# A change to a kernel

A Trainium2 kernel in Tile for eight cores. Each change is traced through the code before it is run; then its result is given, and at the end why.

## The inputs

From the reference program:

~~~python
kernel_name = 'mk_adj_resnorm_d2_adj_r2_b83687'
~~~

The reference program's inputs, by name, type and shape, before any split over the cores:

~~~text
x: bfloat16 [16, 512, 128]
adj: bfloat16 [16, 512, 512]
L0_gnn_w_se: bfloat16 [3, 128]
L0_gnn_b_se: bfloat16 [3]
L0_gnn_conv1_w: bfloat16 [128, 128, 1]
L0_gnn_bn1_g: bfloat16 [128]
L0_gnn_bn1_b: bfloat16 [128]
L0_gnn_bn1_m: bfloat16 [128]
L0_gnn_bn1_v: bfloat16 [128]
L0_gnn_conv2_w: bfloat16 [128, 128, 17]
L0_gnn_bn2_g: bfloat16 [128]
L0_gnn_bn2_b: bfloat16 [128]
L0_gnn_bn2_m: bfloat16 [128]
L0_gnn_bn2_v: bfloat16 [128]
L0_gnn_w_msg: bfloat16 [128, 128]
L0_gnn_b_msg: bfloat16 [128]
L0_gnn_w_ih: bfloat16 [384, 256]
L0_gnn_b_ih: bfloat16 [384]
L0_gnn_w_hh: bfloat16 [384, 128]
L0_gnn_b_hh: bfloat16 [384]
L1_gnn_W: bfloat16 [128, 128]
L1_gnn_bW: bfloat16 [128]
L1_gnn_wai: bfloat16 [1, 128]
L1_gnn_bai: bfloat16 [1]
L1_gnn_waj: bfloat16 [1, 128]
L1_gnn_baj: bfloat16 [1]
~~~

## The kernel

This version passes the check below. Parts that the changes do not touch are left out, as marked.

~~~python
import concourse.tile as tile
from concourse import bass, mybir
from concourse.libnrt import ArmIdentity, fabric_of
AF = mybir.ActivationFunctionType
OP = mybir.AluOpType
ET = mybir.EngineType
BF = mybir.dt.bfloat16
I16 = mybir.dt.int16
F32 = mybir.dt.float32
F32R = mybir.dt.float32r
ALL = ("core_a", "core_b", "hbm")
NB, N, D, TAPS, PAD = 2, 512, 128, 17, 8
MASK_NEG, SINK_NEG = -9000000000000000.0, -1000000000.0
def input_shard_spec():
    return {"x": (ALL, None, None), "adj": (ALL, None, None)}
class Bank:
    def __init__(self, shape, dt, name):
        self.shape, self.dt, self.name = shape, dt, name
        self.users, self.ap, self.spare = 0, None, 0
class Step:
    def __init__(self, ways, reads, writes, bias, lag):
        self.tilt, self.hold, self.pick = 0, 0, -1
        self.ways, self.reads, self.writes, self.bias, self.lag = ways, reads, writes, bias, lag
        self.eng, self.cost, self.fn = ways[0]
        self.deps, self.succ = {}, []
        self.banks = [k for k in reads if isinstance(k, Bank)]
class Plan:
    LAT = {("PE", "PE"): 0, ("V", "V"): 127, ("A", "A"): 142, ("G", "G"): 98, ("G", "V"): 80, ("V", "G"): 190, ("V", "A"): 128,
           ("A", "V"): 152, ("A", "G"): 70, ("V", "PE"): 150}
    def __init__(self):
        self.steps, self.seen_w, self.seen_r, self.bias = [], {}, {}, 0
    def add(self, ways, reads=(), writes=(), lag=0):
        s = Step(ways, list(reads), list(writes), self.bias, lag)
        for k in s.reads:
            for w in self.seen_w.get(k, ()):
                s.deps[w] = True
        for k in s.writes:
            for r in self.seen_r.get(k, ()):
                s.deps[r] = True
            if isinstance(k, Bank):
                for w in self.seen_w.get(k, ()):
                    s.deps[w] = True
        for k in s.reads:
            self.seen_r.setdefault(k, []).append(s)
        for k in s.writes:
            if isinstance(k, Bank):
                self.seen_w[k] = [s]
                self.seen_r[k] = []
            else:
                self.seen_w.setdefault(k, []).append(s)
        for k in set(s.reads + s.writes):
            if isinstance(k, Bank):
                k.users += 1
        s.deps.pop(s, None)
        self.steps.append(s)
        return s
    def lat(self, a, b):
        return a.lag + self.LAT.get((a, b), 200 if a == "PE" else 170 if b == "PE" else 140)
# ... lines 59 to 135 left out
    def emit(self, order, alloc):
        for s, w, t, got in order:
            for k, i in got:
                k.ap = alloc(k, i)
            w[2]()
GH = "nmpT{}"
YH = "n{}"
GATE = (0, 0)
ONE_S = (1, 1)
ADD_M = (1, 1)
HALF = (1, 1)
FORM = "AA"
TILT = []
HOLD = []
PICK = []
GATHERS = [[(0, 4)], [(0, 2), (2, 4)]]
def kernel(tc, ins, outs):
    nc = tc.nc
    V, S, T, G = nc.vector, nc.scalar, nc.tensor, nc.gpsimd
    out = outs[0]
    PIECES = 3
    with tc.sbuf_pool(name="const", bufs=1) as cp, tc.psum_pool(name="banks", bufs=1) as pp:
        def const(shape, dt, name):
            return cp.tile(shape, dt, name=name)
        land = const([128, 8, NB, 512], BF, "land")
        with tc.collective(replica_groups=[list(range(8))], shared_outs=[land[:]], sems=PIECES) as cc, \
                tc.manual_schedule():
            body(tc, nc, V, S, T, G, ins, out, const, pp, land, cc)
def body(tc, nc, V, S, T, G, ins, out, const, pp, land, cc):
    idle = const([128, 512], BF, "idle")
    V.memset(idle[:], 0.0)
    ident = const([128, 128], BF, "ident")
    ones = const([128, 128], BF, "ones")
    V.memset(ones[:], 1.0)
    G.affine_select(out=ident[:], in_=ones[:], compare_op=OP.is_equal, fill=0.0, base=0,
                    pattern=[[-1, 128]], channel_multiplier=1)
# ... lines 172 to 182 left out
    WN = const([128, D], BF, "WN")
# ... lines 184 to 189 left out
    def tokens(src):
        return src.rearrange("(h p k) d -> p h k d", h=2, k=2)
    def tiles(dst):
        return dst.rearrange("p (h k) d -> p h k d", h=2)
    def row(q, t, i, name):
        q(out=t[i:i + 1, :], in_=ins["L0_gnn_" + name][None, :])
# ... lines 196 to 213 left out
    V.memset(nhalf[:], -0.5)
    warm = const([128, 4], F32, "warm")
    S.activation(warm[:], nhalf[:], AF.Exp)
    root = const([128, 2], BF, "root")
    V.memset(root[0:64], 0.07177734375 / 64)
    V.memset(root[64:128], ((4e-5 * D) ** 0.5 - 0.07177734375) / 64)
    sinkc = const([128, 1], F32, "sinkc")
    V.memset(sinkc[:], SINK_NEG)
    Wrep = const([128, 96], BF, "Wrep")
    V.memset(Wrep[:], 0.0)
    hpad = const([128, NB, 2, 266], BF, "hpad")
    V.memset(hpad[:, :, :, 0:4], 0.0)
    V.memset(hpad[:, :, :, 260:], 0.0)
    zS = [const([128, 4, 129], BF, f"zS{b}") for b in range(NB)]
    R = [const([96, 512], F32R, f"R{b}") for b in range(NB)]
    L = [const([96, 512], F32R, f"L{b}") for b in range(NB)]
    for b in range(NB):
        V.memset(zS[b][:, :, 128:129], 1.0)
        if not b:
            V.memset(R[b][32:64].bitcast(F32), -1.0)
            V.memset(L[b][0:32].bitcast(F32), -1.0)
    cen = const([128, 128], BF, "cen")
    cenm = const([128, 128], BF, "cenm")
    plan = Plan()
    def dcost(n, x=1.0):
        return 65 + n / 0.96 / x
    def acost(n, aps=0, sb=0):
        return (93 if sb else 51) + 0.833 * n + 93 * aps
    def dve(n, fn, r, w, x=1.0):
        plan.add([("V", dcost(n, x), fn)], r, w)
    def act(n, fn, r, w, aps=0, sb=0):
        plan.add([("A", acost(n, aps, sb), fn)], r, w)
    def pool(cost, fn, r, w, lag=0):
        plan.add([("G", cost, fn)], r, w, lag)
    def pe(n, fn, r, w):
        plan.add([("PE", 0.514 * n, fn)], r, w)
    def evac(n, dst, src, r, w, x=1.0):
        plan.add([("V", dcost(n, x), lambda: V.tensor_copy(dst, src())), ("A", acost(n), lambda: S.copy(dst, src()))], r, w)
    def either(n, fn, r, w, x=1.0):
        plan.add([("V", dcost(n, x), lambda: fn(V)), ("G", (2.2 if x > 1 else 2.4) * n + 30, lambda: fn(G))], r, w)
    def mm(bank, sub, lhsT, rhs, start, stop, n, r):
        pe(n, lambda: T.matmul(sub(bank.ap), lhsT=lhsT, rhs=rhs, start=start, stop=stop, skip_group_check=True),
           r, [bank])
    def load_vc():
        for k, (dst, src) in enumerate(((vC[0:3, :], ins["L0_gnn_b_ih"].rearrange("(g p) -> g p", p=128)),
                                        (vC[3:6, :], ins["L0_gnn_b_hh"].rearrange("(g p) -> g p", p=128)),
                                        (vC[6:7, :], ins["L1_gnn_wai"][:, :]), (vC[7:8, :], ins["L1_gnn_waj"][:, :]),
                                        (vC[8:9, :], ins["L1_gnn_bW"][None, :]), (bab[0:1, 0:1], ins["L1_gnn_bai"][None, :]),
                                        (bab[0:1, 1:2], ins["L1_gnn_baj"][None, :]))):
            pool(500, lambda dst=dst, src=src: G.dma_start(out=dst, in_=src), [], ["vC" if k < 5 else "bab"], 2000)
    def stay_warm():
        for k in range(4):
            p = Bank([128, 512], F32, f"warm{k}")
            p.spare = 2
            mm(p, whole, idle[:, 0:128], idle[:], True, True, 512, ["warm"])
    def warm_up():
        p = Bank([128, 512], F32, "warmps")
        for k in range(4):
            mm(p, whole, idle[:, 0:128], idle[:], True, True, 512, [])
    whole = lambda ap: ap[:]
    xT = [const([128, 512], BF, f"xT{b}") for b in range(NB)]
    msg = [const([128, 4, 128], BF, f"msg{b}") for b in range(NB)]
    wmT = const([128, 128], BF, "wmT")
    def tposes(bank, srcs, r, n=128, k=128):
        def go():
            for i, s in enumerate(srcs):
                T.transpose(bank.ap[:, i] if len(srcs) > 1 else bank.ap[:], s, ident[0:k, 0:k])
        pe(n * len(srcs), go, r, [bank])
    def x_front(b):
        p = Bank([128, 4, 128], BF, f"xTp{b}")
        tposes(p, [xN[:, b, j] for j in range(4)], [f"x{b}"])
        evac(512, xT[b][:], lambda: p.ap[:].rearrange("p j q -> p (j q)"), [p], [f"xT{b}"], 2)
    def wse_prep():
        p = Bank([128, 3], BF, "wsep")
        tposes(p, [wse[:]], ["wse"], 3, 3)
        dve(9, lambda: V.tensor_copy(Wrep[:].rearrange("c (k w) -> c k w", w=32)[:, :, 0:3],
                                     p.ap[:].unsqueeze(1).broadcast_to([128, 3, 3])), [p], ["Wrep"])
    def sim(b):
        p2 = Bank([96, 512], F32, f"SS{b}")
# ... lines 293 to 303 left out
    def wm_prep():
        p = Bank([128, 128], BF, "wmp")
        tposes(p, [wmN[:]], ["wm"])
        evac(128, wmT[:], lambda: p.ap[:], [p], ["wmT"], 2)
    bmb = const([128, 128], BF, "bmb")
    def bm_prep():
        p = Bank([128, 128], F32, "bmp")
        mm(p, whole, ones[:], bmrow[:], True, True, 128, ["bm"])
        evac(128, bmb[:], lambda: p.ap[:], [p], ["bmb"])
    def message(b):
        p = Bank([128, 4, 128], F32, f"msgp{b}")
        def go():
            if not ADD_M[b]:
                T.matmul(p.ap[:], lhsT=ones[:], rhs=bmrow[:].unsqueeze(1).broadcast_to([128, 4, 128]),
                         start=True, stop=False, skip_group_check=True)
            for j in range(4):
                T.matmul(p.ap[:, j], lhsT=xT[b][:, 128 * j:128 * j + 128], rhs=wmT[:], start=(ADD_M[b] and j == 0),
                         stop=(j == 3), skip_group_check=True)
# ... lines 322 to 326 left out
            plan.add([("V", dcost(512, 4), lambda: V.tensor_scalar(msg[b][:], pre[:], 0.0, None, OP.max)),
                      ("A", acost(512, 0, 1), lambda: S.activation(msg[b][:], pre[:], AF.Relu))], [f"pre{b}"], [f"msg{b}"])
# ... lines 329 to 331 left out
                      ("V", dcost(512), lambda: V.tensor_scalar(msg[b][:], p.ap[:], 0.0, None, OP.max))], [p], [f"msg{b}"])
# ... lines 333 to 339 left out
                def go(i=i, pa=pa, h=h):
                    for j in range(4):
                        T.transpose(pa.ap[:, i, j], adjN[:, b, j].rearrange("p (h q k) -> p h k q", h=2, k=2)[:, h, i],
                                    ident[:])
# ... lines 344 to 379 left out
        p1 = Bank([128, 128], BF, "w1p")
# ... lines 381 to 386 left out
            def go(p=pw, k0=k0, kn=kn):
                for k in range(kn):
                    T.matmul(p.ap[:, k], lhsT=c2v[:, k0 + k], rhs=dg2[:], start=(k == 0), stop=True,
                             skip_group_check=True)
# ... lines 391 to 396 left out
    PARTS = [[(0, 256), (256, 512)] if HALF[b] else [(0, 512)] for b in range(NB)]
    def conv(b):
# ... lines 399 to 413 left out
        ue, to = [const([128, 256], F32, f"{nm}{b}") for nm in ("ue", "to")]
# ... lines 415 to 424 left out
        plan.add([("V", dcost(256, 4) + 63, lambda: V.tensor_scalar(ck[:, 0], hp(ve[:]), bi[:, 1:2], 0.0, OP.add, OP.max)),
                  ("A", acost(256, 1, 1), lambda: S.activation(ck[:, 0], hp(ve[:]), AF.Relu, bias=bi[:, 1:2]))],
                 [f"ve{b}", "bi"], every)
        for t, (lo, hi) in enumerate(PARTS[b]):
            conv_part(b, t, lo // 2, hi // 2, mix, t2, vo, ck)
    def conv_part(b, t, lo, hi, mix, t2, vo, ck):
        n = hi - lo
        q = Bank([128, n], F32, f"cs{b}{t}")
        for a in range(9):
            lhsT, key = (wsum[:, a], "wsum") if a < 8 else (w2T[:, 16], "w2T4")
            mm(q, whole, lhsT, mix[:, a + lo:a + hi], a == 0, a == 8, n, [key, f"mix{b}"])
        dve(n + 64, lambda: V.scalar_tensor_tensor(vo[:, lo:hi], q.ap[:], bi[:, 1:2], t2[:, lo:hi], OP.add, OP.add),
            [q, "bi", f"t2{b}"], [f"vo{b}{t}"])
        dst = ck[:, 1, lo // 128:hi // 128]
        src = vo[:, lo:hi].rearrange("d (h p) -> d h p", p=128)
        plan.add([("V", dcost(n, 4), lambda: V.tensor_scalar(dst, src, 0.0, None, OP.max)),
                  ("A", acost(n, 0, 1), lambda: S.activation(dst, src, AF.Relu))], [f"vo{b}{t}"], [f"xcT{b}{t}"])
    wihT = const([128, 2, 3, 128], BF, "wihT")
    whhT = const([128, 3, 128], BF, "whhT")
    WT = const([128, 128], BF, "WT")
    vi = const([128, 1], BF, "vi")
    vj = const([128, 128], BF, "vj")
    vi8 = const([128, 1], BF, "vi8")
    vj8 = const([128, 128], BF, "vj8")
    vj2 = const([128, 128], BF, "vj2")
    C8 = const([128, 1], F32, "C8")
    bWb = const([128, 128], BF, "bWb")
    bWrep = const([128, 128], BF, "bWrep")
    Cc = const([128, 1], F32, "Cc")
    cab = const([128, 2], F32, "cab")
    brz0 = const([128, 2], F32, "brz0")
# ... lines 456 to 458 left out
    def gate_prep():
        for h in range(2):
            p = Bank([128, 3, 128], BF, f"wih{h}")
            tposes(p, [wihN[:, g, 128 * h:128 * h + 128] for g in range(3)], ["wih"])
            evac(384, wihT[:, h], lambda p=p: p.ap[:], [p], [f"wihT{h}"], 2)
        dve(128, lambda: V.tensor_scalar(whhN[:, 2], whhN[:, 2], 0.5, None, OP.mult), ["whh"], ["whhh"], 4)
        p2 = Bank([128, 3, 128], BF, "whhp")
        tposes(p2, [whhN[:, g] for g in range(3)], ["whh", "whhh"])
        evac(384, whhT[:], lambda: p2.ap[:], [p2], ["whhT"], 2)
        p3 = Bank([128, 9], BF, "vCp")
        tposes(p3, [vC[:]], ["vC"], 9, 9)
        dve(9, lambda: V.tensor_copy(cb[:], p3.ap[:]), [p3], ["cb"])
        dve(2, lambda: V.tensor_tensor(brz0[:], cb[:, 0:2], cb[:, 3:5], OP.add), ["cb"], ["brz0"])
        dve(2, lambda: V.tensor_scalar(brz[:], brz0[:], 0.5, None, OP.mult), ["brz0"], ["brz"])
        dve(2, lambda: V.tensor_scalar(bn[:, 1:2], cb[:, 5:6], 0.5, None, OP.mult), ["cb"], ["bn1"])
        dve(2, lambda: V.tensor_tensor(bn[:, 0:1], cb[:, 2:3], bn[:, 1:2], OP.add), ["cb", "bn1"], ["bn0"])
    def attn_prep():
        p = Bank([128, 128], F32, "WTp")
        mm(p, whole, WN[:], cen[:], True, True, 128, ["W", "cen"])
        evac(128, WT[:], lambda: p.ap[:], [p], ["WT"])
        p2 = Bank([128, 2], F32, "vvp")
        mm(p2, whole, WN[:], cb[:, 6:8], True, True, 10, ["W", "cb"])
        if "B" in FORM:
            dve(1, lambda: V.tensor_copy(vi[:], p2.ap[:, 0:1]), [p2], ["vi"])
            dve(128, lambda: V.tensor_copy(vj[:], p2.ap[:, 1:2].broadcast_to([128, 128])), [p2], ["vj"])
        if "A" in FORM:
            dve(1, lambda: V.tensor_scalar(vi8[:], p2.ap[:, 0:1], 0.8, None, OP.mult), [p2], ["vi8"])
            dve(128, lambda: V.tensor_scalar(vj8[:], p2.ap[:, 1:2].broadcast_to([128, 128]), 0.8, None, OP.mult), [p2], ["vj8"])
            dve(128, lambda: V.tensor_scalar(vj2[:], p2.ap[:, 1:2].broadcast_to([128, 128]), 0.2, None, OP.mult), [p2], ["vj2"])
        dve(128, lambda: V.tensor_copy(bWrep[:], cb[:, 8:9].broadcast_to([128, 128])), ["cb"], ["bWrep"])
        p3 = Bank([128, 136], F32, "bWp")
        def go():
            T.matmul(p3.ap[:, 0:128], lhsT=bWrep[:], rhs=cen[:], start=True, stop=True, skip_group_check=True)
            T.matmul(p3.ap[:, 128:130], lhsT=bWrep[:], rhs=cb[:, 6:8], start=False, stop=False, skip_group_check=True)
            T.matmul(p3.ap[:, 128:130], lhsT=ones[:], rhs=bab[:], start=False, stop=True, skip_group_check=True)
        pe(150, go, ["bWrep", "cb", "bab", "cen"], [p3])
        evac(128, bWb[:], lambda: p3.ap[:, 0:128], [p3], ["bWb"])
        dve(2, lambda: V.tensor_copy(cab[:], p3.ap[:, 128:130]), [p3], ["cab"])
        dve(1, lambda: V.tensor_tensor(Cc[:], cab[:, 0:1], cab[:, 1:2], OP.add), ["cab"], ["Cc"])
        if "A" in FORM:
            dve(1, lambda: V.tensor_scalar(C8[:], Cc[:], 0.8, None, OP.mult), ["Cc"], ["C8"])
    x1T = [const([128, 512], BF, f"x1T{b}") for b in range(NB)]
    x1 = [const([128, 4, 128], BF, f"x1{b}") for b in range(NB)]
    SQ = float(D) ** 0.5
    def gru(b):
        tiles_ = [const([128, 512], BF, f"{nm}{b}") for nm in ("tr", "tz", "q", "zm", "w", "n", "e", "x3")]
        if GATE[b]:
            x3 = tiles_[-1]
            plan.add([("V", dcost(512, 4), lambda: V.tensor_scalar(x3[:], xT[b][:], 3.0, None, OP.mult)),
                      ("G", 1452, lambda: G.tensor_scalar(x3[:], xT[b][:], 3.0, None, OP.mult))], [f"xT{b}"], [f"x3{b}"])
        for t, (lo, hi) in enumerate(PARTS[b]):
            gru_part(b, t, lo, hi, *tiles_)
    def gru_part(b, u, lo, hi, tr, tz, q, zm, w, n, e, x3):
        c, N_, B = slice(lo, hi), hi - lo, f"{b}{u}"
        for dst, name, g in ((tr, "r", 0), (tz, "z", 1)):
            p = Bank([128, N_], F32, f"{name}{B}")
            p.spare = 1
            mm(p, whole, wihT[:, 1, g], nmpT[b][:, c], True, False, N_, ["wihT1", f"nmpT{b}"])
            mm(p, whole, whhT[:, g], xT[b][:, c], False, False, N_, ["whhT", f"xT{b}"])
            mm(p, whole, wihT[:, 0, g], xcT[b][:, c], False, True, N_, ["wihT0", f"xcT{B}"])
            act(N_, lambda p=p, dst=dst, g=g: S.activation(dst[:, c], p.ap[:], AF.Tanh, scale=0.5, bias=brz[:, g:g + 1]),
                [p, "brz"], [f"t{name}{B}"], 1)
        pg = Bank([128, N_], F32, f"ghn{B}")
        pg.spare = 1
        mm(pg, whole, whhT[:, 2], xT[b][:, c], True, True, N_, ["whhT", f"xT{b}", GH.format(b)])
        dve(N_ + 64, lambda: V.scalar_tensor_tensor(q[:, c], pg.ap[:], bn[:, 1:2], tr[:, c], OP.add, OP.mult),
            [f"tr{B}", pg, "bn1"], [f"q{B}"])
        more = GATE[b]
        if not more:
            dve(N_, lambda: V.tensor_scalar(zm[:, c], tz[:, c], -1.0, None, OP.add), [f"tz{B}"], [f"zm{B}"], 4)
            dve(N_, lambda: V.scalar_tensor_tensor(w[:, c], tz[:, c], 3.0, xT[b][:, c], OP.add, OP.mult),
                [f"tz{B}", f"xT{b}"], [f"wx{B}"])
            terms = [(w, f"wx{B}", cen), (e, f"e{B}", cenm)]
        else:
            plan.add([("V", dcost(N_, 2), lambda: V.tensor_tensor(w[:, c], tz[:, c], xT[b][:, c], OP.mult)),
                      ("G", 1107 * N_ / 512, lambda: G.tensor_tensor(w[:, c], tz[:, c], xT[b][:, c], OP.mult))],
                     [f"tz{B}", f"xT{b}"], [f"wx{B}"])
            zm, terms = tz, [(x3, f"x3{b}", cen), (w, f"wx{B}", cen), (n, f"n{B}", cen), (e, f"e{B}", cenm)]
        pi = Bank([128, N_], F32, f"gin{B}")
        pi.spare = 1
        mm(pi, whole, wihT[:, 1, 2], nmpT[b][:, c], True, False, N_, ["wihT1", f"nmpT{b}", GH.format(b)])
        mm(pi, whole, whhT[:, 2], xT[b][:, c], False, False, N_, ["whhT", f"xT{b}"])
        mm(pi, whole, wihT[:, 0, 2], xcT[b][:, c], False, False, N_, ["wihT0", f"xcT{B}"])
        mm(pi, whole, ident[:], q[:, c], False, True, N_, [f"q{B}"])
        act(N_, lambda: S.activation(n[:, c], pi.ap[:], AF.Tanh, bias=bn[:, 0:1]), [pi, "bn0"], [f"n{B}"], 1)
        dve(N_, lambda: V.tensor_tensor(e[:, c], zm[:, c], n[:, c], OP.mult), [f"tz{B}" if more else f"zm{B}", f"n{B}"], [f"e{B}"], 2)
        for h in range(lo // 256, hi // 256):
            K = f"{b}{h}"
            py = Bank([128, 2, 129], F32, f"y{K}")
            for k, (src, key, wt) in enumerate(terms):
                def go(src=src, wt=wt, k=k, py=py, h=h):
                    for i in range(2):
                        c0 = 256 * h + 128 * i
                        T.matmul(py.ap[:, i, 0:128], lhsT=src[:, c0:c0 + 128], rhs=wt[:], start=(i == 0 and k == 0),
                                 stop=(k == len(terms) - 1), skip_group_check=True)
                    if not k:
                        T.matmul(py.ap[:, :, 128], lhsT=ones[:], rhs=root[:], start=False, stop=True,
                                 skip_group_check=True)
                pe(256 if k else 300, go, [key, "cen", "cenm", YH.format(B)] if k < len(terms) - 1 else [key], [py])
            ss, r = [const([128, 2], F32, f"{nm}{K}") for nm in ("ss", "rb")]
            for i in range(2):
                junk = const([128, 129], BF, f"junk{K}{i}")
                act(129, lambda i=i, junk=junk, ss=ss, py=py: S.activation(junk[:], py.ap[:, i], AF.Square, scale=1 / SQ,
                                                                          accum_out=ss[:, i:i + 1]), [py], [f"ss{K}"], 1)
            pool(664, lambda r=r, ss=ss: G.tensor_tensor(r[:], ss[:], nhalf[:, 0:2], OP.pow), [f"ss{K}"], [f"rb{K}"])
            dve(256, lambda h=h, r=r, py=py: V.tensor_tensor(
                x1[b][:, 2 * h:2 * h + 2], py.ap[:, :, 0:128], r[:].unsqueeze(2).broadcast_to([128, 2, 128]), OP.mult),
                [py, f"rb{K}"], [f"x1{K}"])
            pt = Bank([128, 2, 128], BF, f"x1Tp{K}")
            tposes(pt, [x1[b][:, 2 * h + i] for i in range(2)], [f"x1{K}"])
            evac(256, x1T[b][:, 256 * h:256 * h + 256], lambda pt=pt: pt.ap[:].rearrange("p a b -> p (a b)"), [pt],
                 [f"x1T{b}{h}"], 2)
    negm = [const([128, 4, N], BF, f"negm{b}") for b in range(NB)]
    yo = [land[:, 0, b].rearrange("p (j d) -> p j d", j=4) for b in range(NB)]
    def mask(b):
        for j in range(4):
            plan.add([("G", 1880, lambda j=j: G.tensor_scalar(negm[b][:, j], adjN[:, b, j], 0.0, MASK_NEG, OP.is_le, OP.mult)),
                      ("V", dcost(512, 4), lambda j=j: V.tensor_scalar(negm[b][:, j], adjN[:, b, j], 0.0, MASK_NEG,
                                                                       OP.is_le, OP.mult))], [f"adj{b}"], [f"ng{b}{j}"])
    def attn(b):
        form = FORM[b]
        vjx, vix, cx, kj, ki, kc = (vj, vi, Cc, "vj", "vi", "Cc") if form == "B" else (vj8, vi8, C8, "vj8", "vi8", "C8")
        X1T = [f"x1T{b}0", f"x1T{b}1"]
        def natural(sub, lhsT, r, start, stop):
            for h in range(2):
                mm(sub, lambda ap, h=h: ap[:, 256 * h:256 * h + 256], lhsT,
                   x1T[b][:, 256 * h:256 * h + 256].rearrange("d (k p) -> d p k", k=2), start and not h, stop, 256,
                   r + ([f"x1T{b}{h}"] if start else X1T))
        ajb = Bank([128, 512], F32, f"ajb{b}")
        natural(ajb, vjx[:], [kj], True, True)
        ajS = const([128, 512], BF, f"ajS{b}")
        if form == "A":
            evac(512, ajS[:], lambda: ajb.ap[:], [ajb], [f"ajS{b}"])
        pai = Bank([128, 4], F32, f"ai{b}")
        def go():
            for j in range(4):
                T.matmul(pai.ap[:, j:j + 1], lhsT=x1T[b][:, 128 * j:128 * j + 128], rhs=vix[:], start=(j == 0),
                         stop=(j == 3), skip_group_check=True)
        pe(200, go, [ki] + X1T, [pai])
        ai = const([128, 4], F32, f"aiS{b}")
        dve(66, lambda: V.tensor_scalar(ai[:], pai.ap[:], cx[:], None, OP.add), [pai, kc], [f"ai{b}"])
        for h in range(2):
            pz = Bank([128, 2, 128], F32, f"zz{b}{h}")
            def goz(pz=pz, h=h):
                for j in range(2):
                    c0 = 256 * h + 128 * j
                    T.matmul(pz.ap[:, j], lhsT=x1T[b][:, c0:c0 + 128], rhs=WT[:], start=(j == 0),
                             stop=(j == 1), skip_group_check=True)
            pe(256, goz, ["WT", f"x1T{b}{h}"], [pz])
            dve(256, lambda pz=pz, h=h: V.tensor_tensor(zS[b][:, 2 * h:2 * h + 2, 0:128], pz.ap[:],
                                                        bWb[:].unsqueeze(1).broadcast_to([128, 2, 128]), OP.add),
                [pz, "bWb"], [f"zS{b}"])
        for h in range(2):
            K = f"{b}{h}"
            mx, u, m0, M, b1, b2, sk, den, ss, rb = [
                const([128, 2], F32, f"{nm}{K}") for nm in
                ("mx", "u", "m0", "M", "b1", "b2", "sk", "den", "ssb", "rrb")]
            ws = [const([128, 512], F32, f"w{K}{i}") for i in range(2)]
            prs = [const([128, 512], BF, f"pr{K}{i}") for i in range(2)]
            a2 = ai[:, 2 * h:2 * h + 2]
            if form == "B":
                for i in range(2):
                    dve(530, lambda i=i, ws=ws, mx=mx, h=h: V.tensor_tensor_reduce(
                        ws[i][:], ajb.ap[:], negm[b][:, 2 * h + i], scale=1.0, scalar=-3e38, op0=OP.add, op1=OP.max,
                        accum_out=mx[:, i:i + 1]), [ajb, f"ng{b}{2 * h + i}"], [f"mx{K}", f"w{K}{i}"])
                dve(8, lambda u=u, mx=mx, a2=a2: V.tensor_tensor(u[:], mx[:], a2, OP.add), [f"mx{K}", f"ai{b}"], [f"u{K}"])
                dve(8, lambda u=u, m0=m0: V.scalar_tensor_tensor(m0[:], u[:], 0.2, u[:], OP.mult, OP.max), [f"u{K}"], [f"m0{K}"])
                dve(8, lambda M=M, m0=m0: V.tensor_scalar(M[:], m0[:], SINK_NEG, None, OP.max), [f"m0{K}"], [f"M{K}"])
                dve(8, lambda b1=b1, a2=a2, M=M: V.tensor_tensor(b1[:], a2, M[:], OP.subtract), [f"M{K}", f"ai{b}"], [f"b1{K}"])
                dve(8, lambda b2=b2, a2=a2, M=M: V.scalar_tensor_tensor(b2[:], a2, 0.2, M[:], OP.mult, OP.subtract),
                    [f"M{K}", f"ai{b}"], [f"b2{K}"])
                act(2, lambda sk=sk, M=M: S.activation(sk[:], M[:], AF.Exp, bias=sinkc[:], scale=-1.0), [f"M{K}"], [f"sk{K}"])
                for i in range(2):
                    p1, p2 = [const([128, 512], BF, f"{nm}{K}{i}") for nm in ("p1", "p2")]
                    act(512, lambda p1=p1, w=ws[i], b1=b1, i=i: S.activation(p1[:], w[:], AF.Exp, bias=b1[:, i:i + 1]),
                        [f"w{K}{i}", f"b1{K}"], [f"p1{K}{i}"], 1, 1)
                    act(512, lambda p2=p2, w=ws[i], b2=b2, i=i: S.activation(p2[:], w[:], AF.Exp, bias=b2[:, i:i + 1], scale=0.2),
                        [f"w{K}{i}", f"b2{K}"], [f"p2{K}{i}"], 1, 1)
                    plan.add([("V", dcost(512, 2), lambda p1=p1, p2=p2, pr=prs[i]: V.tensor_tensor(pr[:], p1[:], p2[:], OP.max)),
                              ("G", 1107, lambda p1=p1, p2=p2, pr=prs[i]: G.tensor_tensor(
                                  pr[:].bitcast(I16), p1[:].bitcast(I16), p2[:].bitcast(I16), OP.max))],
                             [f"p1{K}{i}", f"p2{K}{i}"], [f"pr{K}{i}"])
            else:
                for i in range(2):
                    j = 2 * h + i
                    rl = const([128, 512], BF, f"rl{K}{i}")
                    plan.add([("V", dcost(512, 4) + 63, lambda rl=rl, j=j: V.tensor_scalar(rl[:], ajS[:], ai[:, j:j + 1], 0.0, OP.add, OP.max)),
                              ("A", acost(512, 1, 1), lambda rl=rl, j=j: S.activation(rl[:], ajS[:], AF.Relu, bias=ai[:, j:j + 1])),
                              ("G", 1961, lambda rl=rl, j=j: G.tensor_scalar(rl[:], ajS[:], ai[:, j:j + 1], 0.0, OP.add, OP.max))],
                             [f"ajS{b}", f"ai{b}"], [f"rl{K}{i}"])
                    pm = Bank([128, 512], F32, f"pm{K}{i}")
                    pm.spare = 1
                    mm(pm, whole, ident[:], negm[b][:, j], True, False, 512, [f"ng{b}{j}"] + X1T)
                    natural(pm, vj2[:], ["vj2"], False, True)
                    dve(524, lambda i=i, ws=ws, mx=mx, rl=rl, pm=pm: V.tensor_tensor_reduce(
                        ws[i][:], rl[:], pm.ap[:], scale=-1.0, scalar=-SINK_NEG, op0=OP.add, op1=OP.min,
                        accum_out=mx[:, i:i + 1]), [f"rl{K}{i}", pm], [f"mx{K}{i}", f"w{K}{i}"])
                    act(512, lambda i=i, ws=ws, mx=mx, pr=prs[i]: S.activation(pr[:], ws[i][:], AF.Exp, scale=-1.0,
                                                                               bias=mx[:, i:i + 1]),
                        [f"w{K}{i}", f"mx{K}{i}"], [f"pr{K}{i}"], 1, 1)
                act(2, lambda sk=sk, mx=mx: S.activation(sk[:], mx[:], AF.Exp, bias=sinkc[:]), [f"mx{K}0", f"mx{K}1"], [f"sk{K}"], 1, 1)
            po = Bank([128, 2, 129], F32, f"po{K}")
            pt = Bank([128, 2, 4, 128], BF, f"pt{K}")
            y = const([128, 2, 129], F32, f"y2{K}")
            for i in range(2):
                def gop(pr=prs[i], pt=pt, i=i):
                    for jm in range(4):
                        T.transpose(pt.ap[:, i, jm], pr[:].rearrange("p (h q k) -> p h k q", h=2, k=2)[:, jm // 2, jm % 2], ident[:])
                pe(512, gop, [f"pr{K}{i}"], [pt])
                pT = const([128, 4, 128], BF, f"pT{K}{i}")
                evac(512, pT[:], lambda pt=pt, i=i: pt.ap[:, i], [pt], [f"pT{K}{i}"], 2)
                def gov(pT=pT, po=po, i=i):
                    for jm in range(4):
                        T.matmul(po.ap[:, i], lhsT=pT[:, jm], rhs=zS[b][:, jm], start=(i == 0 and jm == 0),
                                 stop=(jm == 3), skip_group_check=True)
                pe(516, gov, [f"pT{K}{i}", f"zS{b}"], [po])
            dve(8, lambda den=den, po=po, sk=sk: V.tensor_tensor(den[:], po.ap[:, :, 128], sk[:], OP.add),
                [po, f"sk{K}"], [f"den{K}"])
            dve(8, lambda den=den, y=y: V.tensor_scalar(y[:, :, 128], den[:], (1e-5 * D) ** 0.5, None, OP.mult),
                [f"den{K}"], [f"dd{K}"])
            for i in range(2):
                j = 2 * h + i
                dve(190, lambda y=y, i=i, j=j, po=po, den=den: V.scalar_tensor_tensor(
                    y[:, i, 0:128], x1[b][:, j], den[:, i:i + 1], po.ap[:, i, 0:128], OP.mult, OP.add),
                    [po, f"den{K}", f"x1{K}"], [f"y2{K}{i}"])
                junk = const([128, 129], F32, f"junkb{K}{i}")
                plan.add([("A", acost(129, 1, 1), lambda y=y, i=i, ss=ss, junk=junk: S.activation(
                               junk[:], y[:, i], AF.Square, scale=1 / SQ, accum_out=ss[:, i:i + 1])),
                          ("V", dcost(137), lambda y=y, i=i, ss=ss, junk=junk: V.tensor_tensor_reduce(
                               junk[:], y[:, i], y[:, i], scale=1.0 / D, scalar=0.0, op0=OP.mult, op1=OP.add,
                               accum_out=ss[:, i:i + 1]))], [f"y2{K}{i}", f"dd{K}"], [f"ss2{K}"])
            pool(664, lambda ss=ss, rb=rb: G.tensor_tensor(rb[:], ss[:], nhalf[:, 0:2], OP.pow), [f"ss2{K}"], [f"rrb{K}"])
            plan.add([(e, c, lambda y=y, rb=rb, h=h, o=o: o.tensor_tensor(
                yo[b][:, 2 * h:2 * h + 2], y[:, :, 0:128], rb[:].unsqueeze(2).broadcast_to([128, 2, 128]), OP.mult))
                for e, c, o in (("V", 337, V), ("G", 640, G))], [f"rrb{K}", f"y2{K}0", f"y2{K}1"], [f"yo{K}"])
        for n, (lo, hi) in enumerate(GATHERS[b]):
            pool(400, lambda n=n, lo=lo, hi=hi: gather(b, lo, hi, n + sum(len(g) for g in GATHERS[:b])),
                 [f"yo{b}{h}" for h in range(2) if lo <= 2 * h < hi], [f"sent{b}{n}"], 2500)
            plan.add([("Q", 728 * (hi - lo), lambda: None)], [f"sent{b}{n}"], [f"stored{b}{n}"])
    def gather(b, lo, hi, piece):
        src = yo[b][:, lo:hi].rearrange("p j d -> p (j d)")
        lnd = land[:, :, b, D * lo:D * hi]
        dst = out.rearrange("(r b) (h p k) d -> b h p r (k d)", b=NB, h=2, k=2)[b]
        fab = fabric_of("TRN2")
        everyone = [ArmIdentity(k, n=128) for k in range(128)]
        by_logical = {a.logical: a for a in everyone}
        sem = cc.sems[piece]
        for arm in tc.SwitchCoreId(engines=[ET.Pool, ET.SP], n=128):
            rank = arm.logical % 8
            base = arm.logical - rank
            r0 = by_logical[base].pa
            mask = lambda a: fab.get_dma_mask(a.pa.rid, int(a.pa.se_id), r0.rid, int(r0.se_id))
            if rank:
                cc.remote_dma(lnd[:, rank], src, remote_sem=sem, pid=r0.pnc,
                              routing_id=r0.rid, dma_engine_mask=mask(arm))
            else:
                inc = sum(bin(mask(by_logical[base + r])).count("1") for r in range(1, 8))
                cc.wait_entry_barrier(synchronizes=[])
                cc.wait_inc(sem, inc, acquire=[lnd[:, 1:]])
                for h in range(lo // 2, hi // 2):
                    nc.sync.dma_start(out=dst[h], in_=land[:, :, b, 256 * h:256 * h + 256])
    warm_up()
    plan.bias = -20000
# ... lines 722 to 725 left out
    plan.bias = 30000
# ... lines 727 to 737 left out
        plan.bias = 30000 * (1 - b)
# ... lines 739 to 743 left out
        plan.bias = 0 * (1 - b)
        mask(b)
        attn(b)
    plan.bias = -90000
# ... lines 748 to 752 left out
    plan.arrv, plan.efv = arrivals, engine_free
    best = plan.order(arrivals, engine_free)
    plan.emit(best[1], lambda k, i: pp.tile(k.shape, k.dt, name=k.name, tag=f"bank{i}"))
    return best
~~~

## The check

Each version is built for the chip and then run in the instruction-level simulator with its race detector on. The run must end, and the outputs must be finite and agree with the reference within bounds. A version can fail by a data race, a semaphore race, a deadlock, NaN or inf, wrong values, a read of memory that it has not written, or a refusal by the build. The simulator fills memory that was never written with NaN and refuses most reads of bytes that still belong to an earlier tile. Tile gives a tile its slot at its first write; tiles of one tag take their slots in the order in which the code first writes them, while other ready work may be reordered; a deadlock over slots is found when the kernel is built. The race detector takes semaphore waits and drains, with what follows from them, as order. Queue order serves between TensorE's matmuls and transposes, except in the row-tile case below; on another engine it does not order a compute instruction's write after an earlier compute instruction's read, whatever the distance. It also counts as data races, when nothing orders them, two engines on one PSUM bank and 32-partition quadrant, reads included; two matmuls from different row tiles of one tiling mode into one bank and quadrant; and two Pool instructions in which different Q7 cores both read or both write the same 16 partitions, the cores being counted from each operand's start partition. A wait on an engine's compute instruction covers its earlier compute instructions. Most reads of SBUF or PSUM bytes last written under another tensor's name are refused, padding included.

## Change 1, to the kernel above

~~~diff
--- before.py
+++ after.py
@@ -26,7 +26,7 @@
         self.banks = [k for k in reads if isinstance(k, Bank)]
 class Plan:
     LAT = {("PE", "PE"): 0, ("V", "V"): 127, ("A", "A"): 142, ("G", "G"): 98, ("G", "V"): 80, ("V", "G"): 190, ("V", "A"): 128,
-           ("A", "V"): 152, ("A", "G"): 70, ("V", "PE"): 150}
+           ("A", "V"): 152, ("A", "G"): 70, ("V", "PE"): 150, ("A", "PE"): 155}
     def __init__(self):
         self.steps, self.seen_w, self.seen_r, self.bias = [], {}, {}, 0
     def add(self, ways, reads=(), writes=(), lag=0):
@@ -214,6 +214,8 @@
     V.memset(nhalf[:], -0.5)
     warm = const([128, 4], F32, "warm")
     S.activation(warm[:], nhalf[:], AF.Exp)
+    share = const([128, 128], BF, "share")
+    V.memset(share[:], 1.0 / 128)
     root = const([128, 2], BF, "root")
     V.memset(root[0:64], 0.07177734375 / 64)
     V.memset(root[64:128], ((4e-5 * D) ** 0.5 - 0.07177734375) / 64)
@@ -225,10 +227,12 @@
     V.memset(hpad[:, :, :, 0:4], 0.0)
     V.memset(hpad[:, :, :, 260:], 0.0)
     zS = [const([128, 4, 129], BF, f"zS{b}") for b in range(NB)]
+    wide = [const([128, 4, N + 1], F32, f"w{b}") for b in range(NB)]
     R = [const([96, 512], F32R, f"R{b}") for b in range(NB)]
     L = [const([96, 512], F32R, f"L{b}") for b in range(NB)]
     for b in range(NB):
         V.memset(zS[b][:, :, 128:129], 1.0)
+        V.memset(wide[b][:, :, 512:513], -SINK_NEG)
         if not b:
             V.memset(R[b][32:64].bitcast(F32), -1.0)
             V.memset(L[b][0:32].bitcast(F32), -1.0)
@@ -478,13 +482,9 @@
         evac(128, WT[:], lambda: p.ap[:], [p], ["WT"])
         p2 = Bank([128, 2], F32, "vvp")
         mm(p2, whole, WN[:], cb[:, 6:8], True, True, 10, ["W", "cb"])
-        if "B" in FORM:
-            dve(1, lambda: V.tensor_copy(vi[:], p2.ap[:, 0:1]), [p2], ["vi"])
-            dve(128, lambda: V.tensor_copy(vj[:], p2.ap[:, 1:2].broadcast_to([128, 128])), [p2], ["vj"])
-        if "A" in FORM:
-            dve(1, lambda: V.tensor_scalar(vi8[:], p2.ap[:, 0:1], 0.8, None, OP.mult), [p2], ["vi8"])
-            dve(128, lambda: V.tensor_scalar(vj8[:], p2.ap[:, 1:2].broadcast_to([128, 128]), 0.8, None, OP.mult), [p2], ["vj8"])
-            dve(128, lambda: V.tensor_scalar(vj2[:], p2.ap[:, 1:2].broadcast_to([128, 128]), 0.2, None, OP.mult), [p2], ["vj2"])
+        dve(1, lambda: V.tensor_scalar(vi8[:], p2.ap[:, 0:1], 0.8, None, OP.mult), [p2], ["vi8"])
+        dve(128, lambda: V.tensor_scalar(vj8[:], p2.ap[:, 1:2].broadcast_to([128, 128]), 0.8, None, OP.mult), [p2], ["vj8"])
+        dve(128, lambda: V.tensor_scalar(vj2[:], p2.ap[:, 1:2].broadcast_to([128, 128]), 0.2, None, OP.mult), [p2], ["vj2"])
         dve(128, lambda: V.tensor_copy(bWrep[:], cb[:, 8:9].broadcast_to([128, 128])), ["cb"], ["bWrep"])
         p3 = Bank([128, 136], F32, "bWp")
         def go():
@@ -495,20 +495,18 @@
         evac(128, bWb[:], lambda: p3.ap[:, 0:128], [p3], ["bWb"])
         dve(2, lambda: V.tensor_copy(cab[:], p3.ap[:, 128:130]), [p3], ["cab"])
         dve(1, lambda: V.tensor_tensor(Cc[:], cab[:, 0:1], cab[:, 1:2], OP.add), ["cab"], ["Cc"])
-        if "A" in FORM:
-            dve(1, lambda: V.tensor_scalar(C8[:], Cc[:], 0.8, None, OP.mult), ["Cc"], ["C8"])
+        dve(1, lambda: V.tensor_scalar(C8[:], Cc[:], 0.8, None, OP.mult), ["Cc"], ["C8"])
     x1T = [const([128, 512], BF, f"x1T{b}") for b in range(NB)]
     x1 = [const([128, 4, 128], BF, f"x1{b}") for b in range(NB)]
     SQ = float(D) ** 0.5
     def gru(b):
-        tiles_ = [const([128, 512], BF, f"{nm}{b}") for nm in ("tr", "tz", "q", "zm", "w", "n", "e", "x3")]
-        if GATE[b]:
-            x3 = tiles_[-1]
-            plan.add([("V", dcost(512, 4), lambda: V.tensor_scalar(x3[:], xT[b][:], 3.0, None, OP.mult)),
-                      ("G", 1452, lambda: G.tensor_scalar(x3[:], xT[b][:], 3.0, None, OP.mult))], [f"xT{b}"], [f"x3{b}"])
+        tiles_ = [const([128, 512], BF, f"{nm}{b}") for nm in ("tr", "tz", "q", "zm", "w", "n", "e", "w0", "x3")]
+        x3 = tiles_[-1]
+        plan.add([("V", dcost(512, 4), lambda: V.tensor_scalar(x3[:], xT[b][:], 3.0, None, OP.mult)),
+                  ("G", 1452, lambda: G.tensor_scalar(x3[:], xT[b][:], 3.0, None, OP.mult))], [f"xT{b}"], [f"x3{b}"])
         for t, (lo, hi) in enumerate(PARTS[b]):
             gru_part(b, t, lo, hi, *tiles_)
-    def gru_part(b, u, lo, hi, tr, tz, q, zm, w, n, e, x3):
+    def gru_part(b, u, lo, hi, tr, tz, q, zm, w, n, e, w0, x3):
         c, N_, B = slice(lo, hi), hi - lo, f"{b}{u}"
         for dst, name, g in ((tr, "r", 0), (tz, "z", 1)):
             p = Bank([128, N_], F32, f"{name}{B}")
@@ -526,8 +524,11 @@
         more = GATE[b]
         if not more:
             dve(N_, lambda: V.tensor_scalar(zm[:, c], tz[:, c], -1.0, None, OP.add), [f"tz{B}"], [f"zm{B}"], 4)
-            dve(N_, lambda: V.scalar_tensor_tensor(w[:, c], tz[:, c], 3.0, xT[b][:, c], OP.add, OP.mult),
-                [f"tz{B}", f"xT{b}"], [f"wx{B}"])
+            def wpool():
+                G.tensor_tensor(w0[:, c], tz[:, c], xT[b][:, c], OP.mult)
+                G.tensor_tensor(w[:, c], w0[:, c], x3[:, c], OP.add)
+            plan.add([("V", dcost(N_ + 64), lambda: V.scalar_tensor_tensor(w[:, c], tz[:, c], 3.0, xT[b][:, c], OP.add, OP.mult)),
+                      ("G", 4.4 * N_ + 100, wpool)], [f"tz{B}", f"xT{b}", f"x3{b}"], [f"wx{B}"])
             terms = [(w, f"wx{B}", cen), (e, f"e{B}", cenm)]
         else:
             plan.add([("V", dcost(N_, 2), lambda: V.tensor_tensor(w[:, c], tz[:, c], xT[b][:, c], OP.mult)),
@@ -541,7 +542,7 @@
         mm(pi, whole, wihT[:, 0, 2], xcT[b][:, c], False, False, N_, ["wihT0", f"xcT{B}"])
         mm(pi, whole, ident[:], q[:, c], False, True, N_, [f"q{B}"])
         act(N_, lambda: S.activation(n[:, c], pi.ap[:], AF.Tanh, bias=bn[:, 0:1]), [pi, "bn0"], [f"n{B}"], 1)
-        dve(N_, lambda: V.tensor_tensor(e[:, c], zm[:, c], n[:, c], OP.mult), [f"tz{B}" if more else f"zm{B}", f"n{B}"], [f"e{B}"], 2)
+        either(N_, lambda o: o.tensor_tensor(e[:, c], zm[:, c], n[:, c], OP.mult), [f"tz{B}" if more else f"zm{B}", f"n{B}"], [f"e{B}"], 2)
         for h in range(lo // 256, hi // 256):
             K = f"{b}{h}"
             py = Bank([128, 2, 129], F32, f"y{K}")
@@ -561,9 +562,12 @@
                 act(129, lambda i=i, junk=junk, ss=ss, py=py: S.activation(junk[:], py.ap[:, i], AF.Square, scale=1 / SQ,
                                                                           accum_out=ss[:, i:i + 1]), [py], [f"ss{K}"], 1)
             pool(664, lambda r=r, ss=ss: G.tensor_tensor(r[:], ss[:], nhalf[:, 0:2], OP.pow), [f"ss{K}"], [f"rb{K}"])
-            dve(256, lambda h=h, r=r, py=py: V.tensor_tensor(
-                x1[b][:, 2 * h:2 * h + 2], py.ap[:, :, 0:128], r[:].unsqueeze(2).broadcast_to([128, 2, 128]), OP.mult),
-                [py, f"rb{K}"], [f"x1{K}"])
+            def onact(h=h, r=r, py=py):
+                for i in range(2):
+                    S.activation(x1[b][:, 2 * h + i], py.ap[:, i, 0:128], AF.Copy, scale=r[:, i:i + 1])
+            plan.add([("V", dcost(256), lambda h=h, r=r, py=py: V.tensor_tensor(
+                          x1[b][:, 2 * h:2 * h + 2], py.ap[:, :, 0:128], r[:].unsqueeze(2).broadcast_to([128, 2, 128]), OP.mult)),
+                      ("A", 2 * acost(128, 1), onact)], [py, f"rb{K}"], [f"x1{K}"])
             pt = Bank([128, 2, 128], BF, f"x1Tp{K}")
             tposes(pt, [x1[b][:, 2 * h + i] for i in range(2)], [f"x1{K}"])
             evac(256, x1T[b][:, 256 * h:256 * h + 256], lambda pt=pt: pt.ap[:].rearrange("p a b -> p (a b)"), [pt],
@@ -576,8 +580,7 @@
                       ("V", dcost(512, 4), lambda j=j: V.tensor_scalar(negm[b][:, j], adjN[:, b, j], 0.0, MASK_NEG,
                                                                        OP.is_le, OP.mult))], [f"adj{b}"], [f"ng{b}{j}"])
     def attn(b):
-        form = FORM[b]
-        vjx, vix, cx, kj, ki, kc = (vj, vi, Cc, "vj", "vi", "Cc") if form == "B" else (vj8, vi8, C8, "vj8", "vi8", "C8")
+        vjx, vix, cx, kj, ki, kc = vj8, vi8, C8, "vj8", "vi8", "C8"
         X1T = [f"x1T{b}0", f"x1T{b}1"]
         def natural(sub, lhsT, r, start, stop):
             for h in range(2):
@@ -587,8 +590,7 @@
         ajb = Bank([128, 512], F32, f"ajb{b}")
         natural(ajb, vjx[:], [kj], True, True)
         ajS = const([128, 512], BF, f"ajS{b}")
-        if form == "A":
-            evac(512, ajS[:], lambda: ajb.ap[:], [ajb], [f"ajS{b}"])
+        evac(512, ajS[:], lambda: ajb.ap[:], [ajb], [f"ajS{b}"])
         pai = Bank([128, 4], F32, f"ai{b}")
         def go():
             for j in range(4):
@@ -604,66 +606,38 @@
                     c0 = 256 * h + 128 * j
                     T.matmul(pz.ap[:, j], lhsT=x1T[b][:, c0:c0 + 128], rhs=WT[:], start=(j == 0),
                              stop=(j == 1), skip_group_check=True)
-            pe(256, goz, ["WT", f"x1T{b}{h}"], [pz])
-            dve(256, lambda pz=pz, h=h: V.tensor_tensor(zS[b][:, 2 * h:2 * h + 2, 0:128], pz.ap[:],
-                                                        bWb[:].unsqueeze(1).broadcast_to([128, 2, 128]), OP.add),
-                [pz, "bWb"], [f"zS{b}"])
+                T.matmul(pz.ap[:], lhsT=share[:], rhs=bWb[:].unsqueeze(1).broadcast_to([128, 2, 128]), start=False,
+                         stop=True, skip_group_check=True)
+            pe(512, goz, ["WT", "bWb", f"x1T{b}{h}"], [pz])
+            evac(256, zS[b][:, 2 * h:2 * h + 2, 0:128], lambda pz=pz: pz.ap[:], [pz], [f"zS{b}"])
         for h in range(2):
             K = f"{b}{h}"
-            mx, u, m0, M, b1, b2, sk, den, ss, rb = [
-                const([128, 2], F32, f"{nm}{K}") for nm in
-                ("mx", "u", "m0", "M", "b1", "b2", "sk", "den", "ssb", "rrb")]
-            ws = [const([128, 512], F32, f"w{K}{i}") for i in range(2)]
-            prs = [const([128, 512], BF, f"pr{K}{i}") for i in range(2)]
-            a2 = ai[:, 2 * h:2 * h + 2]
-            if form == "B":
-                for i in range(2):
-                    dve(530, lambda i=i, ws=ws, mx=mx, h=h: V.tensor_tensor_reduce(
-                        ws[i][:], ajb.ap[:], negm[b][:, 2 * h + i], scale=1.0, scalar=-3e38, op0=OP.add, op1=OP.max,
-                        accum_out=mx[:, i:i + 1]), [ajb, f"ng{b}{2 * h + i}"], [f"mx{K}", f"w{K}{i}"])
-                dve(8, lambda u=u, mx=mx, a2=a2: V.tensor_tensor(u[:], mx[:], a2, OP.add), [f"mx{K}", f"ai{b}"], [f"u{K}"])
-                dve(8, lambda u=u, m0=m0: V.scalar_tensor_tensor(m0[:], u[:], 0.2, u[:], OP.mult, OP.max), [f"u{K}"], [f"m0{K}"])
-                dve(8, lambda M=M, m0=m0: V.tensor_scalar(M[:], m0[:], SINK_NEG, None, OP.max), [f"m0{K}"], [f"M{K}"])
-                dve(8, lambda b1=b1, a2=a2, M=M: V.tensor_tensor(b1[:], a2, M[:], OP.subtract), [f"M{K}", f"ai{b}"], [f"b1{K}"])
-                dve(8, lambda b2=b2, a2=a2, M=M: V.scalar_tensor_tensor(b2[:], a2, 0.2, M[:], OP.mult, OP.subtract),
-                    [f"M{K}", f"ai{b}"], [f"b2{K}"])
-                act(2, lambda sk=sk, M=M: S.activation(sk[:], M[:], AF.Exp, bias=sinkc[:], scale=-1.0), [f"M{K}"], [f"sk{K}"])
-                for i in range(2):
-                    p1, p2 = [const([128, 512], BF, f"{nm}{K}{i}") for nm in ("p1", "p2")]
-                    act(512, lambda p1=p1, w=ws[i], b1=b1, i=i: S.activation(p1[:], w[:], AF.Exp, bias=b1[:, i:i + 1]),
-                        [f"w{K}{i}", f"b1{K}"], [f"p1{K}{i}"], 1, 1)
-                    act(512, lambda p2=p2, w=ws[i], b2=b2, i=i: S.activation(p2[:], w[:], AF.Exp, bias=b2[:, i:i + 1], scale=0.2),
-                        [f"w{K}{i}", f"b2{K}"], [f"p2{K}{i}"], 1, 1)
-                    plan.add([("V", dcost(512, 2), lambda p1=p1, p2=p2, pr=prs[i]: V.tensor_tensor(pr[:], p1[:], p2[:], OP.max)),
-                              ("G", 1107, lambda p1=p1, p2=p2, pr=prs[i]: G.tensor_tensor(
-                                  pr[:].bitcast(I16), p1[:].bitcast(I16), p2[:].bitcast(I16), OP.max))],
-                             [f"p1{K}{i}", f"p2{K}{i}"], [f"pr{K}{i}"])
-            else:
-                for i in range(2):
-                    j = 2 * h + i
-                    rl = const([128, 512], BF, f"rl{K}{i}")
-                    plan.add([("V", dcost(512, 4) + 63, lambda rl=rl, j=j: V.tensor_scalar(rl[:], ajS[:], ai[:, j:j + 1], 0.0, OP.add, OP.max)),
-                              ("A", acost(512, 1, 1), lambda rl=rl, j=j: S.activation(rl[:], ajS[:], AF.Relu, bias=ai[:, j:j + 1])),
-                              ("G", 1961, lambda rl=rl, j=j: G.tensor_scalar(rl[:], ajS[:], ai[:, j:j + 1], 0.0, OP.add, OP.max))],
-                             [f"ajS{b}", f"ai{b}"], [f"rl{K}{i}"])
-                    pm = Bank([128, 512], F32, f"pm{K}{i}")
-                    pm.spare = 1
-                    mm(pm, whole, ident[:], negm[b][:, j], True, False, 512, [f"ng{b}{j}"] + X1T)
-                    natural(pm, vj2[:], ["vj2"], False, True)
-                    dve(524, lambda i=i, ws=ws, mx=mx, rl=rl, pm=pm: V.tensor_tensor_reduce(
-                        ws[i][:], rl[:], pm.ap[:], scale=-1.0, scalar=-SINK_NEG, op0=OP.add, op1=OP.min,
-                        accum_out=mx[:, i:i + 1]), [f"rl{K}{i}", pm], [f"mx{K}{i}", f"w{K}{i}"])
-                    act(512, lambda i=i, ws=ws, mx=mx, pr=prs[i]: S.activation(pr[:], ws[i][:], AF.Exp, scale=-1.0,
-                                                                               bias=mx[:, i:i + 1]),
-                        [f"w{K}{i}", f"mx{K}{i}"], [f"pr{K}{i}"], 1, 1)
-                act(2, lambda sk=sk, mx=mx: S.activation(sk[:], mx[:], AF.Exp, bias=sinkc[:]), [f"mx{K}0", f"mx{K}1"], [f"sk{K}"], 1, 1)
+            mx, den, ss, rb = [const([128, 2], F32, f"{nm}{K}") for nm in ("mx", "den", "ssb", "rrb")]
+            ws, sk = wide[b][:, 2 * h:2 * h + 2], const([128, 2, 514], BF, f"pr{K}")
+            for i in range(2):
+                j = 2 * h + i
+                rl = const([128, 512], BF, f"rl{K}{i}")
+                plan.add([("V", dcost(512, 4) + 63, lambda rl=rl, j=j: V.tensor_scalar(rl[:], ajS[:], ai[:, j:j + 1], 0.0, OP.add, OP.max)),
+                          ("A", acost(512, 1, 1), lambda rl=rl, j=j: S.activation(rl[:], ajS[:], AF.Relu, bias=ai[:, j:j + 1])),
+                          ("G", 1961, lambda rl=rl, j=j: G.tensor_scalar(rl[:], ajS[:], ai[:, j:j + 1], 0.0, OP.add, OP.max))],
+                         [f"ajS{b}", f"ai{b}"], [f"rl{K}{i}"])
+                pm = Bank([128, 512], F32, f"pm{K}{i}")
+                pm.spare = 1
+                mm(pm, whole, ident[:], negm[b][:, j], True, False, 512, [f"ng{b}{j}"] + X1T)
+                natural(pm, vj2[:], ["vj2"], False, True)
+                dve(524, lambda i=i, ws=ws, mx=mx, rl=rl, pm=pm: V.tensor_tensor_reduce(
+                    ws[:, i, 0:512], rl[:], pm.ap[:], scale=-1.0, scalar=-SINK_NEG, op0=OP.add, op1=OP.min,
+                    accum_out=mx[:, i:i + 1]), [f"rl{K}{i}", pm], [f"mx{K}{i}", f"w{K}{i}"])
+                act(512, lambda i=i, ws=ws, mx=mx, sk=sk: S.activation(sk[:, i, 0:513], ws[:, i], AF.Exp, scale=-1.0,
+                                                                           bias=mx[:, i:i + 1]),
+                    [f"w{K}{i}", f"mx{K}{i}"], [f"pr{K}{i}"], 1, 1)
             po = Bank([128, 2, 129], F32, f"po{K}")
             pt = Bank([128, 2, 4, 128], BF, f"pt{K}")
             y = const([128, 2, 129], F32, f"y2{K}")
             for i in range(2):
-                def gop(pr=prs[i], pt=pt, i=i):
+                def gop(pr=sk[:, i, 0:512], pt=pt, i=i):
                     for jm in range(4):
-                        T.transpose(pt.ap[:, i, jm], pr[:].rearrange("p (h q k) -> p h k q", h=2, k=2)[:, jm // 2, jm % 2], ident[:])
+                        T.transpose(pt.ap[:, i, jm], pr.rearrange("p (h q k) -> p h k q", h=2, k=2)[:, jm // 2, jm % 2], ident[:])
                 pe(512, gop, [f"pr{K}{i}"], [pt])
                 pT = const([128, 4, 128], BF, f"pT{K}{i}")
                 evac(512, pT[:], lambda pt=pt, i=i: pt.ap[:, i], [pt], [f"pT{K}{i}"], 2)
@@ -672,8 +646,8 @@
                         T.matmul(po.ap[:, i], lhsT=pT[:, jm], rhs=zS[b][:, jm], start=(i == 0 and jm == 0),
                                  stop=(jm == 3), skip_group_check=True)
                 pe(516, gov, [f"pT{K}{i}", f"zS{b}"], [po])
-            dve(8, lambda den=den, po=po, sk=sk: V.tensor_tensor(den[:], po.ap[:, :, 128], sk[:], OP.add),
-                [po, f"sk{K}"], [f"den{K}"])
+            dve(8, lambda den=den, po=po, sk=sk: V.tensor_tensor(den[:], po.ap[:, :, 128], sk[:, :, 512], OP.add),
+                [po, f"pr{K}0", f"pr{K}1"], [f"den{K}"])
             dve(8, lambda den=den, y=y: V.tensor_scalar(y[:, :, 128], den[:], (1e-5 * D) ** 0.5, None, OP.mult),
                 [f"den{K}"], [f"dd{K}"])
             for i in range(2):
@@ -688,9 +662,13 @@
                                junk[:], y[:, i], y[:, i], scale=1.0 / D, scalar=0.0, op0=OP.mult, op1=OP.add,
                                accum_out=ss[:, i:i + 1]))], [f"y2{K}{i}", f"dd{K}"], [f"ss2{K}"])
             pool(664, lambda ss=ss, rb=rb: G.tensor_tensor(rb[:], ss[:], nhalf[:, 0:2], OP.pow), [f"ss2{K}"], [f"rrb{K}"])
+            def yact(y=y, rb=rb, h=h):
+                for i in range(2):
+                    S.activation(yo[b][:, 2 * h + i], y[:, i, 0:128], AF.Copy, scale=rb[:, i:i + 1])
             plan.add([(e, c, lambda y=y, rb=rb, h=h, o=o: o.tensor_tensor(
                 yo[b][:, 2 * h:2 * h + 2], y[:, :, 0:128], rb[:].unsqueeze(2).broadcast_to([128, 2, 128]), OP.mult))
-                for e, c, o in (("V", 337, V), ("G", 640, G))], [f"rrb{K}", f"y2{K}0", f"y2{K}1"], [f"yo{K}"])
+                for e, c, o in (("V", 337, V), ("G", 570, G))] + [("A", 2 * acost(128, 1, 1), yact)],
+                [f"rrb{K}", f"y2{K}0", f"y2{K}1"], [f"yo{K}"])
         for n, (lo, hi) in enumerate(GATHERS[b]):
             pool(400, lambda n=n, lo=lo, hi=hi: gather(b, lo, hi, n + sum(len(g) for g in GATHERS[:b])),
                  [f"yo{b}{h}" for h in range(2) if lo <= 2 * h < hi], [f"sent{b}{n}"], 2500)
~~~

### Trace

1. Hunks in order.
 (a) `LAT` gains `("A", "PE"): 155`, a planner estimate.
 (b) New const `share` [128,128] BF, set to 1/128.
 (c) New list `wide`, [128,4,513] F32, named `f"w{b}"`. Column 512 is set to `-SINK_NEG`.
 (d) `attn_prep` loses its form B branch; vi8, vj8, vj2 and C8 are always made.
 (e) `gru` gets a ninth tile `w0` and makes `x3` for both batches.
 (f) `wx` may run on Pool through `wpool`.
 (g) `e` may run on Pool.
 (h) `x1` may be made by ScalarE.
 (i) `attn` loses form B.
 (j) The bias `bWb` is added to `pz` by a matmul, and `zS` comes from an evacuation.
 (k) `ws` becomes a slice of `wide`; `sk` becomes [128,2,514] BF, holding the probabilities and the sink.
 (l) `den` reads `sk[:, :, 512]`.
 (m) `yo` may be made by ScalarE.

2. Hunk (a). `LAT` only feeds ordering estimates. Dependencies sit in `s.deps`, untouched. `order` is left out, but a changed number alters its choice, not the edges.

3. Hunk (b) with (j). Does the matmul add exactly `bWb`? All 128 rows of `bWb` are equal, because `lhsT=bWrep[:]` has one value per row repeated in every column, so every output partition receives the same sum. `share` holds 1/128 = 2^-7, exact in bf16; 128 equal bf16 products sum to the bias. The first matmul `j == 0` has `start=True`, clears the bank's bits and writes columns 0-127. `j = 1` overwrites columns 128-255, whose bits are clear. The third matmul, with `start=False`, finds the bits set over all 256 columns and adds. The size is 1,024 bytes of a 2,048-byte bank. The Trainium skill's PSUM page gives that per-column overwrite-or-add rule. `bWb` is now in the `pe` reads. The addition closes as correct.

4. Hunk (d) with (i). `FORM = "AA"`, so the retained branch is the one that already ran. `vi` and `vj` have no remaining reader. `[p2]` precedes every vi8/vj8/vj2 read through the plan keys.

5. Hunk (f). `wpool` writes `w0 = tz*xT` and then `w = w0 + x3`, where `x3 = 3*xT`; that equals `(tz+3)*xT`. The second Pool instruction reads the partitions the same Q7 core wrote, and both start at partition 0. Tile adds the wait on the first. The reads list includes `x3{b}`, so x3 has a writer before. All operands are SBUF. The extra bf16 roundings of `w0` and `x3` are small.

6. Hunk (g). `e` on Pool reads `zm` or `tz` and `n`, all SBUF, legal for Pool.

7. Hunks (h) and (m). ScalarE Copy with a `[128,1]` scale slice of `r` or `rb` computes `scale*in`. `py` is fp32 PSUM and `y` is SBUF, both readable by ScalarE; outputs are SBUF. `x1{K}` and `yo{K}` remain the keys read afterwards.

8. Hunk (k), values. Column 512 of `wide` holds 1e9. The activation computes exp(-1e9 + mx), as the old `S.activation(sk[:], mx[:], AF.Exp, bias=sinkc[:])` did with `SINK_NEG`. Output columns 0-512 of each row i are written. Column 513 is never written and no line reads it: `gop` takes `0:512` and `den` takes `512`. The reads of `den` are now `pr{K}0` and `pr{K}1`, so both rows are complete. No stale read arises here.

9. Hunk (k), space. Per partition, `wide` totals 2·4·513·4 = 16,416 bytes against the removed eight `ws` of 2,048, 16,384 bytes. The growth is `w0` plus `share` and a few bytes of padding; small.

10. Hunk (c), names. `wide` gives `const([128, 4, N + 1], F32, f"w{b}")`, names "w0" and "w1". `gru` gives `const([128, 512], BF, f"{nm}{b}")` with `nm` running over `"tr", "tz", "q", "zm", "w", "n", "e", "w0", "x3"`. For b = 0 the tile `w` is named "w0"; for b = 1 it is "w1". The new `w0` tiles are "w00" and "w01" and meet no printed name. The old `ws` were "w000" and similar, and did not meet "w0". Do two tiles called "w0" share a slot?

11. `const` is `return cp.tile(shape, dt, name=name)` in a pool with `bufs=1`. There is no tag argument and no assigned variable, so only the name can tell one const tile from another, unless the builder makes every nameless tag unique. `land`, `idle`, `ident`, `zS0` and dozens more are live at once with `bufs=1`, so their tags cannot be one common tag. The kernel also keeps names apart where two tiles play the same part: `ss` and `ssb`, `rb` and `rrb`, `junk` and `junkb`. The tag therefore follows the name, and "w0" is one slot sized to the larger tile, 8,208 bytes.

12. The life of the slot for b = 0. The first write is `V.memset(wide[b][:, :, 512:513], -SINK_NEG)`, issued during the constant setup before the plan is emitted; it takes the single slot. The release of `wide[0]` waits for all its accessors, the last of which is the activation reading `ws[:, i]` in `attn(0)`, h = 1. The other tile named "w0" has its first write in `gru_part(0, 0, ...)`: `scalar_tensor_tensor(w[:, c], ...)`, or the second instruction of `wpool`. That write needs the slot.

13. Can `attn(0)` finish before `gru(0)` writes `w`? The tensor_tensor_reduce into `ws` reads `pm`, whose matmuls read `x1T0`. `x1T0` comes from `x1`, then `py`, whose terms include `(w, f"wx{B}", cen)`. So the accessors of `wide[0]` depend on `wx00` and `wx01`, which wait for the slot that `wide[0]` holds. The same cycle exists for b = 1 with "w1", since `GATE = (0, 0)` puts both batches on the same branch.

14. Does the engine choice or `order` escape it? Either engine for `wx` writes the same `w` tile, and plan edges force `wx` before `py` in every order. The memset comes earlier than both. The cycle is independent of the schedule.

15. Remaining names. `sk` is "pr{K}", that is "pr00" to "pr11"; the former "pr{K}{i}" are gone. `share`, `x30` and `x31` stand alone in the printed lines. `wide` would also be overwritten in address only if slots were handed over early, but the release rule on accessors means waiting instead.

16. Weighing. Arithmetic, operands and written bytes close in the other hunks. The shared name "w0"/"w1" in a one-slot pool makes the GRU's first write wait for a tile whose readers depend on that write. This is certain on every order and is met when the kernel is built, ahead of any simulated read. What remains uncertain is whether the builder gives equal names equal tags; step 11 supports it. The forecast is a slot deadlock at build.

Verdict before the run: it deadlocks (chance of passing: 17 in 100).

### Result

The version deadlocked.

~~~text
concourse.bass_interp.DeadlockException: Deadlock detected!
Tile w0_244 (needed by I-614, InstTensorScalarPtr from kernel.py::530) is waiting for a slot of tag 'w0' (without tag= or offset=, a tile's tag is its name) of pool 'const' (bufs=1); all of that tag's slots are held by w0_166.
If the tiles on a line above must be live at the same time, raise bufs= for their tag or give some of them another tag.
Core 0, ins I-626, InstTensorScalarPtr from kernel.py::526 deadlocked waiting for instruction I-614, InstTensorScalarPtr from kernel.py::530 to start in instruction I-626
Core 0, ins I-629, InstTensorScalarPtr from kernel.py::530 deadlocked waiting for instruction I-626, InstTensorScalarPtr from kernel.py::526 to start in instruction I-629
Core 0, ins I-636, InstTensorScalarPtr from kernel.py::526 deadlocked waiting for instruction I-629, InstTensorScalarPtr from kernel.py::530 to start in instruction I-636
Core 0, ins I-638, InstMatmult from kernel.py::553 deadlocked waiting for instruction I-614, InstTensorScalarPtr from kernel.py::530 to complete in instruction I-638
Core 0, ins I-639, InstMatmult from kernel.py::553 deadlocked waiting for instruction I-614, InstTensorScalarPtr from kernel.py::530 to complete in instruction I-639
Core 0, ins I-639, InstMatmult from kernel.py::553 deadlocked waiting for instruction I-638, InstMatmult from kernel.py::553 to start in instruction I-639
Core 0, ins I-640, InstMatmult from kernel.py::556 deadlocked waiting for instruction I-638, InstMatmult from kernel.py::553 to start in instruction I-640
Core 0, ins I-640, InstMatmult from kernel.py::556 deadlocked waiting for instruction I-639, InstMatmult from kernel.py::553 to start in instruction I-640
Core 0, ins I-641, InstTensorTensor from kernel.py::545 deadlocked waiting for instruction I-626, InstTensorScalarPtr from kernel.py::526 to complete in instruction I-641
Core 0, ins I-641, InstTensorTensor from kernel.py::545 deadlocked wa
~~~

## Trying a fix

Steps 10 to 13 found this fault: w0_244, first written by I-614 at line 530, needs the one slot of tag 'w0' in pool 'const', held by w0_166, the `wide[0]` tile. `f"w{b}"` and the GRU's `f"{nm}{b}"` with `nm` "w" give both tiles the same name. A repair can give `wide` a name of its own, which also frees "w1".

~~~diff
--- before.py
+++ after.py
@@ -228,5 +228,5 @@
     V.memset(hpad[:, :, :, 260:], 0.0)
     zS = [const([128, 4, 129], BF, f"zS{b}") for b in range(NB)]
-    wide = [const([128, 4, N + 1], F32, f"w{b}") for b in range(NB)]
+    wide = [const([128, 4, N + 1], F32, f"wide{b}") for b in range(NB)]
     R = [const([96, 512], F32R, f"R{b}") for b in range(NB)]
     L = [const([96, 512], F32R, f"L{b}") for b in range(NB)]
~~~

With tags "wide0" and "wide1" the GRU's `w` tiles own "w0" and "w1", so the cycle is gone for both batches. The split costs 2,048 more bytes per partition, 1,024 for each `w` tile, which should fit. A second fault may have been hidden: new engine choices change the order of banks, `share` adds a matmul to `pz`, and Pool may now make `wx` and `e`. The printed lines show no fault there. Chance of passing: 85 in 100.

The patched version passed the check.

The run confirms that a name of its own for `wide` cures the fault for the check, and for both batches. It adds no wait and gives up no part of the change; the patched version was not run on a chip. The pass does not show which engine `wx`, `e`, `x1` and `yo` took, and no hunk was tested alone, so neither `wpool` nor the `share` matmul is proven by itself.

## Why change 1 failed

The message states the deciding rule: a tile made without `tag=` or `offset=` has its name as its tag, and `const` passes only `name=`. In a pool with `bufs=1`, two tiles of equal name then share one slot. Before the change the reduction's outputs were named `f"w{K}{i}"`, four characters such as `w000`, which kept them apart from the GRU's `f"{nm}{b}"`.

On a chip. The build stops while the instructions are being ordered, so no program exists and nothing reaches a chip.

The trace in hindsight. The forecast was right. Step 10 decided it by writing out the names for b = 0 and b = 1; steps 12 and 13 gave the holder and the circle.

The patched version passed, so the space sufficed.

Step 11 inferred the tag rule, and the message settles it. Steps 2 and 14 lean on `order`, which is left out; the circle in step 13 follows from printed reads and writes. The printed message does not name the circle for b = 1, and the patch, which renames both tiles, does not test it separately. The patched version keeps every other line of the change, so its pass agrees with steps 3, 5 and 8 for the lines that the plan chose to run; the alternatives that it did not choose stay untested.

To carry over. When a change adds a tile with a generated name to a `bufs=1` pool, expand every name template and look for an equal name. If two meet, check whether any use of the first tile, a read or a write, depends on the second tile's first write or is held behind it in the fixed order of the instructions. Sharing a slot is no fault where every use of the first tile can finish before that write.
